# A change to a kernel

A Trainium2 kernel in raw Bass. Each change is traced through the code before it is run; then its result is given, and at the end why.

## The inputs

The reference program's inputs, by name, type and shape:

~~~text
x: float32 [8, 256, 512]
ctx_2048: float32 [8, 256, 512]
g_xattn: float32 [2]
g_ffn: float32 [2]
L0_xattn_w: float32 [512]
L0_xattn_u: float32 [512]
L0_ffn_W1: float32 [2048, 512]
L0_ffn_W2: float32 [512, 2048]
L0_ffn_W3: float32 [2048, 512]
L1_xattn_time_decay: float32 [512]
L1_xattn_time_first: float32 [512]
L1_ffn_gate_w: float32 [8, 512]
L1_ffn_w1: float32 [8, 1024, 512]
L1_ffn_w2: float32 [8, 512, 1024]
L1_ffn_w3: float32 [8, 1024, 512]
~~~

## The kernel

This version passes the check below. Parts that the changes do not touch are left out, as marked.

~~~python
import collections
import itertools
from contextlib import ExitStack
import concourse.bass as bass
from concourse import mybir
F32 = mybir.dt.float32
F16 = mybir.dt.float16
I32 = mybir.dt.int32
ALU = mybir.AluOpType
ACT = mybir.ActivationFunctionType
AX = mybir.AxisListType.X
P = 128
BATCH, T, D = 8, 256, 512
TOK = BATCH * T
NT = 512
NG = TOK // NT
NB = NT // T
C = D // P
W = C * NT
H = 2048
J = H // P
E, I = 8, 1024
IC = I // P
TILES = NT // P
EPS = 1e-5
JITTER2 = 0.02
SW = 256.0
# ... lines 28 to 35 stand in the diff
LIST = E * TOK + SPARE + AHEAD * P
EXPERT = 2 * C * I + IC * D
U = NT
EU = EXPERT // U
UP_PIECES = C * I // U
NU = E * EU
RING = 4
QUEUES = 2
ADD, SUB, MUL, MAXO = ALU.add, ALU.subtract, ALU.mult, ALU.max
# ... lines 45 to 49 left out
STEPS = [("stats", 0, 0), ("r0", 0, 3), ("newton", 1, 0), ("norm", 1, 2), ("kT0", 2, 1), ("e0", 2, 2), ("k0", 2, 3),
         ("kT1", 3, 1), ("e1", 3, 2), ("k1", 3, 3), ("ln", 4, 1), ("den", 4, 2), ("rec", 4, 3), ("num", 5, 2), ("mix", 6, 2),
         ("yT0", 8, 0), ("add0", 8, 0), ("yT1", 8, 1), ("add1", 9, 0), ("r2", 9, 2), ("newton2", 9, 2), ("norm2", 10, 1),
         ("xh", 10, 3)]
TAIL = {"pre": [("xl", 11, 0)],
        "post": [("xT0", 11, 0), ("kt0", 11, 0), ("xl", 11, 0), ("xT1", 11, 1), ("kt1", 11, 2), ("last", 12, 0), ("raw", 12, 0)]}
EARLY = {"stats": (1, 0), "r0": (1, 1), "newton": (1, 3), "norm": (1, 3)}
# ... lines 57 to 62 stand in the diff
            ("h", 1), "yT1", "add1", "r2", "newton2", ("w", 1), "norm2", ("h", 2), "xT0", "xh0", "xl0", "xT1", "xh1",
            "xl1", ("h", 3)]
QORDER = [u for k, u in (x for x in PROLOGUE if isinstance(x, tuple)) if k == "q"]
LATE = {1: 2, 2: 3, 3: 4, 5: 5, 6: 6, 7: 7}
EPILOGUE = [("post", NG - 1, s) for s, _, _ in STEPS + TAIL["post"]] + [("post", NG - 1, s) for s, _ in GATE_STEPS]
# ... lines 68 to 73 left out
def steps_beside(g, j, place):
    n, found = J * g + j, []
    for kind, gb in BRANCHES:
        if (kind, gb) in FIRST:
            steps = [(s,) + EARLY.get(s, (d, at)) if (kind, gb) == ("pre", 1) else (s, d, at) for s, d, at in STEPS + TAIL[kind]]
# ... lines 79 to 84 stand in the diff
    return list(range(first, first + UNITS[g][j]))
LEND, LENT, GIVEN = max(LATE), 26, 30
MORE = 2
def unit_places():
    done = list(itertools.accumulate(n for row in UNITS for n in row))
    last = [-1] * RING + [done[LEND] - 1] * MORE + [done[GIVEN] - 1] * MORE
    uses, places = [0] * (RING + 2 * MORE), []
    for u in range(NU):
# ... lines 93 to 96 left out
        places.append((k, uses[k], last[k]))
        uses[k], last[k] = uses[k] + 1, u
    return places
PLACES = unit_places()
# ... lines 101 to 107 stand in the diff
            order += steps_beside(g, j, 0) + steps_beside(g, j, 1)
# ... lines 109 to 115 stand in the diff
            return ctx.enter_context(nc.sbuf_tensor(name, shape, dt))
        def sem(name):
            return ctx.enter_context(nc.semaphore(name))
        xn_rows = nc.dram_tensor("xn_rows", (TOK + P, 2 * D), F16).ap()
        e16 = nc.dram_tensor("e16", (NU * P, 2 * U), F16).ap()
        row_list = nc.dram_tensor("row_list", (LIST, 2), I32).ap()
        weights = sb("weights", [P, 2 * EXPERT], F32)
        w16 = weights[:, :].bitcast(F16)
        wj = w16.rearrange("p (j w s n) -> p j w s n", j=J, w=3, s=2)
        X = sb("X", [P, NG, TILES, D], F32)
        V = sb("V", [P, W], F32)
        A1 = sb("A1", [P, W], F32)
        E1 = sb("E1", [P, W], F32)
# ... lines 129 to 131 left out
        raw = sb("raw", [P, RING, U], F32)
        halves = sb("halves", [P, RING, 2, U], F16)
        hs = sb("hs", [P, 2, 2, NT], F16)
# ... lines 135 to 144 left out
        ones1 = sb("ones1", [P, P], F16)
        gw = sb("gw", [P, C, E], F32)
        entry = sb("entry", [P, 2, TOK // P, 2], I32)
        ebs = sb("ebs", [P, E], F32)
        dsc = sb("dsc", [P, E], F32)
        blk = sb("blk", [P, 16], F32)
# ... lines 151 to 155 left out
        r4 = [sb(f"r4_{n}", [P, TILES], F32) for n in range(4)]
        a16 = sb("a16", [P, 2, TILES, E], F16)
        cum = sb("cum", [P, E], F32)
        pos = sb("pos", [P, 2, TOK // P], I32)
        cnt = sb("cnt", [P, 6, E], F32)
# ... lines 161 to 170 stand in the diff
        HBANKS = [2, 3, 4, 5, 0, 1]
        side = PS[:, S0:S0 + 2, :].rearrange("p b n -> p (b n)")
        names = """const_in hot_in idn_in gains_th dec_ready eu_ready zeroed
            w_hi w_lo q_bf q_hi q_lo had_out had_hi had_lo spare_in
            v_in stats_done r0_done newton_done norm_done side_full e1_done scan_done den_done ln_done rec_done
            y_done y2_done add_done xh_done xl_done kt_done raw_done xrh_done xrl_done
# ... lines 177 to 182 stand in the diff
        xs_in = [sem(f"xs_in{n}") for n in range(2)]
        w_in = [sem(f"w_in{n}") for n in range(2)]
        q_in = [sem(f"q_in{n}") for n in range(4)]
        wl = [sem(f"expert_in{n}") for n in range(QUEUES)]
        unit_in = [sem(f"unit_in{n}") for n in range(RING + 2 * MORE)]
        unit_out = [sem(f"unit_out{n}") for n in range(RING + 2 * MORE)]
        idx_s = [sem(f"idx_in{n}") for n in range(AHEAD)]
        row_s = [sem(f"rows_in{n}") for n in range(AHEAD)]
        rowT = [sem(f"rows_turned{n}") for n in range(TURNS)]
# ... lines 192 to 199 stand in the diff
        later = lambda t, c: seq(t, c)[:, :, 1:T]
        before = lambda t, c: seq(t, c)[:, :, 0:T - 1]
        half = lambda t, a: t[:, :].rearrange("p (c a t) -> p c a t", c=C, t=T)[:, :, a, :]
        xr = SQ[:, :].bitcast(F16).rearrange("p (i s d) -> p i s d", i=TILES, s=2)
        flat = lambda t: t.rearrange("p r n -> p (r n)")
# ... lines 205 to 211 left out
        def q_dst(u, h):
            return wj[:, bass.ds(u, 4, 4), 2, h, :]
        four = lambda t: t.rearrange("p (j d) -> p j d", d=D)
        raws = [raw[:, k, :] for k in range(RING)] + [X[:, g, i, :] for g in (3, 0) for i in range(MORE)]
        pairs = ([halves[:, k, :, :] for k in range(RING)] +
# ... lines 217 to 223 stand in the diff
        xTf = [xsv[:, n * 2 * D:(n + 1) * 2 * D].rearrange("p (c n) -> p c n", n=P) for n in range(TURNS)]
        sil = [A1[:, 0:I], A1[:, I:2 * I]]
        aTb = [SQ[:, n * I:(n + 1) * I].bitcast(F16) for n in range(2)] + [xsv[:, (2 + n) * 2 * I:(3 + n) * 2 * I] for n in range(2)]
        aTt = [t.rearrange("p (c s n) -> p s c n", s=2, c=IC) for t in aTb]
        aTf = [t.rearrange("p (c n) -> p c n", n=P) for t in aTb]
        hid = [E1[:, n * I:(n + 1) * I].bitcast(F16).rearrange("p (c s n) -> p c s n", s=2, n=P) for n in range(2)]
# ... lines 230 to 235 stand in the diff
            sp.dma_start(gn[:, :], gains).then_inc(s["hot_in"], 16)
            sp.dma_start(xg(0), x_tm[0, :, :]).then_inc(x_in[0], 16)
            sp.dma_start(idn[:, :], ident).then_inc(s["idn_in"], 16)
            def load_q(u):
                sp.dma_start(qstage[u], w2t[:, 4 * u:4 * u + 4, :].rearrange("p j d -> p (j d)")).then_inc(q_in[u], 16)
# ... lines 241 to 244 left out
            sp.dma_start(V[:, :], ctx_cm[0, :, :]).then_inc(s["v_in"], 16)
            sp.dma_start(wstage[0], w13[0, :, :]).then_inc(w_in[0], 16)
            for t, a in CONSTS:
                sp.dma_start(t, a).then_inc(s["const_in"], 16)
# ... lines 249 to 279 left out
            for u in range(NU):
                if u in due:
                    to_channels(due[u])
                sp.wait_ge(s["unit_lo"], u + 1)
                sp.dma_start(e16[u * P:(u + 1) * P, :].rearrange("p (s n) -> p s n", s=2), pairs[PLACES[u][0]]).then_inc(unit_out[PLACES[u][0]], 16)
                load_units(u)
                if u == lent:
                    for k in range(RING, RING + MORE):
                        sp.wait_ge(unit_out[k], 16 * USES[k])
# ... lines 289 to 310 stand in the diff
                gp.wait_ge(s["spare_in"], 48)
                gp.wait_ge(s["pos_done"], g + 1)
                gp.wait_ge(s["const_in"], 16 * len(CONSTS))
                for i in range(g * TILES, (g + 1) * TILES):
                    for k in range(2):
                        gp.indirect_dma_start(row_list, bass.IndirectOffsetOnAxis(ap=pos[:, k, i:i + 1], axis=0),
                                              entry[:, k, i, :], None).then_inc(s["scat_done"], 16)
            roots = [0]
            def root(kind, g, second):
                n = 2 * branch_index(kind, g) + second
                gp.wait_ge(s["stats_done"], 2 * n + 2)
                gp.wait_ge(s["newton_done"], n)
                roots[0] += 1
                gp.tensor_scalar(rt[:, 0, :], mv[:, :, 1], EPS, None, ADD).then_inc(s["gchain"], 1)
                gp.wait_ge(s["gchain"], roots[0])
                gp.tensor_tensor(rt[:, 0, :], rt[:, 0, :], eps[:, 1:2].to_broadcast([P, TILES]), ALU.pow).then_inc(s["r0_done"], 1)
            gp.wait_ge(s["zeroed"], 1)
            root("pre", 0, 0)
            root("pre", 0, 1)
            for g in range(NG):
                for j in range(J):
                    for place in range(4):
# ... lines 333 to 344 stand in the diff
            gp.wait_ge(s["x3_out"], 16 * NG)
            for k in range(RING + MORE, RING + 2 * MORE):
                gp.wait_ge(unit_out[k], 16 * USES[k])
            def first_row(i):
                return gp.value_load(table[0:1, 2, bass.ds(i, 1)], min_val=0, max_val=LIST - P)
            def load_list(i, n, k):
                gp.dma_start(idxt[:, k, :], row_list[bass.ds(first_row(i), P), :]).then_inc(idx_s[k], 16)
            def load_out_list(i, par):
                gp.dma_start(outl[:, par, :], row_list[bass.ds(first_row(i), P), :]).then_inc(out_s[par], 16)
            def gather(i, n, k):
                gp.wait_ge(idx_s[k], 16 * n)
                gp.sem_inc(s["gathers"], 1)
                gp.indirect_dma_start(grow[k], None, xn_rows, bass.IndirectOffsetOnAxis(ap=idxt[:, k, 0:1], axis=0)).then_inc(row_s[k], 16)
            def add_out(i, n, par, last=False):
                if not (isinstance(i, int) and i == 0):
                    gp.wait_ge(ysto[1 - par], 16 * (n - 1 + par))
                    gp.sem_inc(s["gathers"], 1)
                if not last:
                    load_out_list(i + 1, 1 - par)
                gp.wait_ge(s["y_ready"], i + 2)
                gp.sem_inc(s["gathers"], 1)
                gp.indirect_dma_start(out, bass.IndirectOffsetOnAxis(ap=outl[:, par, 0:1], axis=0), yt[par], None, compute_op=ADD).then_inc(ysto[par], 16)
            load_list(0, 1, 0)
            load_list(1, 1, 1)
            gather(0, 1, 0)
            for i in range(2, AHEAD):
# ... lines 371 to 376 stand in the diff
                        gp.wait_ge(rowT[(k - 1) % TURNS], 16 * (AHEAD // TURNS * (n - 1) + (k - 1) // TURNS + 1))
                    gather(i + AHEAD - 1, n + (k > 0), (k + AHEAD - 1) % AHEAD)
                    gp.wait_ge(row_s[k], 16 * n)
                    gp.sem_inc(s["gathers"], 1)
                    load_list(i + AHEAD, n + 1, k)
                add_out(i, (AHEAD // 2) * (n - 1) + k // 2 + 1, k % 2, last)
# ... lines 383 to 396 left out
        def _(act):
            chain = [0]
            def link(ins):
                chain[0] += 1
                ins.then_inc(s["achain"], 1)
                act.wait_ge(s["achain"], chain[0])
# ... lines 403 to 526 left out
            for item in PROLOGUE:
                if isinstance(item, str):
                    run("pre", 0, item)
                elif item[0] != "b":
                    {"w": w_high, "q": q_high, "h": had_high}[item[0]](item[1])
# ... lines 532 to 540 stand in the diff
                act.dma_start_transpose(xTf[k % TURNS], grow[k]).then_inc(rowT[k % TURNS], 16)
            def block(i, n, k):
                par = k % 2
                act.wait_ge(s["h1_done"], i + 1)
                act.wait_ge(s["act_done"], i + 1)
                act.activation(sil[0], h1, ACT.Silu, scale=1.0 / (SW * SX)).then_inc(s["sil_done"], 1)
                if not (isinstance(i, int) and i + TURNS - 1 >= SLOTS):
                    if not (isinstance(i, int) and i == 0):
                        act.wait_ge(s["up_done"], i + 1)
                    turn_rows(i + TURNS - 1, n + (k + TURNS - 1) // AHEAD + 1, (k + TURNS - 1) % AHEAD)
                act.wait_ge(s["act_done"], i + 2)
                if not (isinstance(i, int) and i < 2):
                    act.wait_ge(hidT[(k - 2) % TURNS], 16 * (AHEAD // TURNS * n + (k - 2) // TURNS + 1))
                act.activation(hid[par][:, :, 0, :], act8, ACT.Copy).then_inc(s["aT_used"], 1)
                act.wait_ge(s["aTl_done"], i + 1)
                if not (isinstance(i, int) and i < TURNS):
# ... lines 557 to 562 stand in the diff
            for k in range(AHEAD):
                block(k, 0, k)
            rounds = SLOTS // AHEAD
# ... lines 566 to 571 left out
        def _(ve):
            chain = [0]
            def link(ins):
                chain[0] += 1
                ins.then_inc(s["vchain"], 1)
                ve.wait_ge(s["vchain"], chain[0])
# ... lines 578 to 611 left out
            def run(kind, g, step):
# ... lines 613 to 672 left out
                elif step in ("gate1", "gate1b"):
# ... lines 674 to 677 left out
                    mx1, mx2, w_, sm = (t[:, :] for t in r4)
# ... lines 679 to 698 left out
                    ve.tensor_tensor(f, oh1, oh2, ADD).then_inc(s["d_done"], 1)
                    ve.wait_ge(s["d_done"], g + 1)
                    for i in range(TILES):
# ... lines 702 to 707 stand in the diff
                    ve.wait_ge(s["ex_done"], g + 1)
                    for k, (d, keep) in enumerate(((d1, keep1), (d2, keep2))):
                        link(ve.tensor_tensor(d, d, keep, MUL))
# ... lines 711 to 713 left out
                elif step == "ranked":
                    ve.wait_ge(s["side_full"], FILLS.index((kind, g, "rank")) + 1)
                    rk = side[:, 0:TILES * E].rearrange("p (i e) -> p i e", e=E)
                    wide_i = lambda t: t.rearrange("p (o e) -> p o e", o=1).to_broadcast([P, TILES, E])
                    _, oh1, oh2, _, _, _, _, _, f, tmp = (t[:, :, :] for t in q)
                    link(ve.tensor_tensor(f, rk, wide_i(ebs[:, :]), ADD))
                    for k, oh in enumerate((oh1, oh2)):
                        link(ve.tensor_tensor(tmp, oh, f, MUL))
                        link(ve.tensor_reduce(r4[3][:, :], tmp, AX, ADD))
                        ins = ve.tensor_copy(pos[:, k, g * TILES:(g + 1) * TILES], r4[3][:, :])
# ... lines 724 to 749 left out
                ve.scalar_tensor_tensor(pairs[PLACES[u][0]][:, 1, :], raws[PLACES[u][0]], SW, pairs[PLACES[u][0]][:, 0, :], MUL, SUB).then_inc(s["unit_lo"], 1)
# ... lines 751 to 757 left out
                ve.scalar_tensor_tensor(sg[:, n % 2, :], sg[:, n % 2, :], SH / (SW * SX), bank(BBANK), MUL, MUL).then_inc(s["hid_done"], 1)
# ... lines 759 to 772 left out
            def resid(g):
                ve.wait_ge(s["down_done"], J * (g + 1))
                o = PS[:, OUT0:OUT0 + TILES, :].rearrange("p b n -> p (b n)")
                ve.scalar_tensor_tensor(xg(g), o, sc[:, 2:3], xg(g), MUL, ADD).then_inc(s["resid_done"], 1)
                ve.wait_ge(s["resid_done"], g + 1)
            for item in PROLOGUE:
                if isinstance(item, str):
                    run("pre", 0, item)
                else:
                    {"b": butterflies, "w": w_low, "q": q_low, "h": had_low}[item[0]](item[1])
# ... lines 783 to 794 stand in the diff
            link(ve.memset(cnt[:, 3, :], 1.0))
            link(ve.tensor_tensor_scan(cnt[:, 2, :], cnt[:, 3, :], cnt[:, 1, :], 0.0, MUL, ADD))
            link(ve.tensor_scalar(cnt[:, 4, :], cnt[:, 2, :], 1.0, None, ADD))
            link(ve.tensor_copy(starts[:, :], cnt[:, 4, :]))
            sno3 = sno[:, :].rearrange("p (s o) -> p s o", o=1).to_broadcast([P, COLS, E])
# ... lines 800 to 810 stand in the diff
            link(ve.tensor_scalar(sl[:, 3, :], sl[:, 0, :], 16.0 * (EU // 2 // QUEUES), 16.0 * (UP_PIECES // QUEUES), MUL, ADD))
            link(ve.tensor_copy(table[:, 3, :], sl[:, 3, :]))
            link(ve.tensor_scalar(sl[:, 1, :], sl[:, 0, :], 1.0, None, ALU.is_equal))
            for e in range(3, E, 2):
# ... lines 815 to 821 stand in the diff
                if not (isinstance(i, int) and i == 0):
                    ve.wait_ge(s["aT_used"], i)
                    ve.wait_ge(s["aTl_done"], i)
                ve.scalar_tensor_tensor(sil[1], sil[0], SH / (SW * SX), h3, MUL, MUL).then_inc(s["act_done"], 1)
            def hidden_low(i, par):
                ve.wait_ge(s["aT_used"], i + 1)
                ve.tensor_tensor(hid[par][:, :, 1, :], act8, hid[par][:, :, 0, :], SUB).then_inc(s["aTl_done"], 1)
            def evac_y(i, n, par):
                ve.wait_ge(s["slot_down"], i + 2)
                ve.wait_ge(out_s[par], 16 * n)
                ve.tensor_scalar(yt[par], bank(6 + par), outl_w[:, par, 1:2], None, MUL).then_inc(s["y_ready"], 1)
            ve.memset(cnt[:, 5, 0:1], 0.0).then_inc(s["act_done"], 1)
            ve.memset(cnt[:, 5, 1:2], 0.0).then_inc(s["y_ready"], 1)
            def block(i, n, par):
                hidden(i)
                if not (isinstance(i, int) and i < 2):
                    if not (isinstance(i, int) and i < 4):
                        ve.wait_ge(ysto[par], 16 * (n - 1))
                    evac_y(i - 2, n, par)
# ... lines 841 to 850 stand in the diff
        @blockv.tensor
        def _(te):
            PAIRS = ((0, 0), (0, 1), (1, 0))
            def side_free(fill):
# ... lines 855 to 860 left out
                elif step in ("yT0", "yT1"):
                    te.wait_ge(s["add_done"], 2 * b + a + 1)
                elif step == "last":
# ... lines 864 to 869 stand in the diff
                    te.wait_ge(s["kt_done"], 2 * g + a + 1)
            def run(kind, g, step):
                if (kind, g, step) not in FILLS:
                    return
                b, fill, a = branch_index(kind, g), FILLS.index((kind, g, step)), 2 * int(step.endswith("1"))
                side_free(fill)
                if step in ("kT0", "kT1", "xT0", "xT1"):
                    te.wait_ge(s["idn_in"], 16)
                    te.wait_ge(s["norm_done"], 2 * b + (step[0] == "x") + 1)
                    for c in (a, a + 1):
                        for i in range(TILES):
                            ins = te.transpose(bank(S0 + c - a)[:, i * P:(i + 1) * P], A1[:, i * D + c * P:i * D + (c + 1) * P], idn[:, :])
                elif step in ("yT0", "yT1"):
                    te.wait_ge(s[("y_done", "y2_done")[a // 2]], b + 1)
                    for i in (a, a + 1):
                        for c in range(C):
                            ins = te.transpose(bank(S0 + i - a)[:, c * P:(c + 1) * P], ch(V, c)[:, i * P:(i + 1) * P], idn[:, :])
                elif step == "last":
                    te.wait_ge(s["kt_done"], 2 * g + 2)
                    te.wait_ge(s["const_in"], 16 * len(CONSTS))
# ... lines 890 to 895 stand in the diff
                        o = bank(S0)[:, i * E:(i + 1) * E]
                        te.matmul(o, tris[:, :], a16[:, 0, i, :], start=True, stop=False)
                        ins = te.matmul(o, ones1[:, :], a16[:, 1, i, :], start=False, stop=True)
                ins.then_inc(s["side_full"], 1)
            def up(g, j):
                n = J * g + j
                for bk, w, sem_, free in ((ABANK, 0, "a_done", "sil1_done"), (BBANK, 1, "b_done", "hid_done")):
                    if n:
                        te.wait_ge(s[free], n)
                    for k, (a, b) in enumerate(PAIRS):
                        for c in range(C):
                            ins = te.matmul(bank(bk), wj[:, j, w, a, c * P:(c + 1) * P], xs[:, g % 2, b, c, :],
                                            start=(k == 0 and c == 0), stop=(k == 2 and c == C - 1))
                    ins.then_inc(s[sem_], 1)
            def down(g, j):
# ... lines 911 to 914 left out
                for i in range(TILES):
                    for k, (a, b) in enumerate(PAIRS):
                        ins = te.matmul(bank(OUT0 + i), hs[:, n % 2, b, i * P:(i + 1) * P], wj[:, j, 2, a, :],
                                        start=j == 0 and k == 0, stop=j == J - 1 and k == 2)
                ins.then_inc(s["down_done"], 1)
            for item in PROLOGUE:
                if isinstance(item, str):
                    run("pre", 0, item)
                elif item[0] == "h":
# ... lines 924 to 927 left out
                    for a in range(4):
                        if 4 * b + a >= 6:
                            te.wait_ge(s["had_lo"], 4 * b + a - 5)
                        for n, (k, half) in enumerate((k, half) for k in range(4) for half in range(2)):
                            sign = bin(a & k).count("1") % 2
                            ins = te.matmul(bank(HBANKS[(4 * b + a) % 6]), hads[:, sign, :], wj[:, 4 * b + k, 2, half, :], start=(n == 0), stop=(n == 7))
                        ins.then_inc(s["had_out"], 1)
            te.wait_ge(s["had_lo"], 16)
            for g in range(NG):
                for j in range(J):
# ... lines 938 to 948 left out
                    for step in steps_beside(g, j, 1):
                        run(*step)
# ... lines 951 to 969 stand in the diff
                te.wait_ge(rowT[k], 16 * n)
                if not (isinstance(i, int) and i == 0):
                    te.wait_ge(s["sil_done"], i)
                for n in range(2 * I // NT):
                    if n == I // NT:
                        te.wait_ge(s["act_done"], i + 1)
                    for c in range(C):
                        for m, (b, a) in enumerate(ROWS_FIRST):
                            ins = te.matmul(bank(n), xTt[k][:, b, c, :], weights_of(off, 2 * I // NT * c + n, a),
                                            start=(c == 0 and m == 0), stop=(c == C - 1 and m == 2))
                    if n == I // NT - 1:
                        ins.then_inc(s["h1_done"], 1)
                ins.then_inc(s["up_done"], 1)
            def experts_down(i, n, k, loads, off, after=None):
# ... lines 984 to 988 left out
                for c in range(IC):
                    for m, (b, a) in enumerate(ROWS_FIRST):
                        ins = te.matmul(bank(6 + k % 2), aTt[k][:, b, c, :], weights_of(off, 2 * C * I // U + c, a),
# ... lines 992 to 997 left out
            def block(i, n, k, last=False):
                first, need = isinstance(i, int) and i < 2, []
                if not first:
                    need_down, off_down = load_need(i - 2), load_off(i - 2)
                if not last:
                    off_up = load_off(i + 1)
                if not first:
                    experts_down(i - 2, n + (k - 2) // TURNS, (k - 2) % TURNS, need_down, off_down,
                                 lambda: None if last else need.append(load_need(i + 1)))
                elif not last:
                    need.append(load_need(i + 1))
                if not last:
                    experts_up(i + 1, n + (k + 1) // TURNS, (k + 1) % TURNS, need[0], off_up)
# ... lines 1011 to 1021 left out
def kernel(**inputs):
# ... lines 1023 to 1037 left out
    lower = np.arange(P)
# ... lines 1039 to 1041 left out
    arrays = {
# ... lines 1043 to 1055 left out
        "ones16": np.ones((P, P), np.float16),
        "tok_id": np.stack([np.broadcast_to(lower[:, None] + P * np.arange(TOK // P), (2, P, TOK // P)).transpose(1, 0, 2),
                            np.zeros((P, 2, TOK // P), np.int64)], 3).astype(np.int32),
# ... lines 1059 to 1064 stand in the diff
    }
    arrays = {k: np.ascontiguousarray(v) for k, v in arrays.items()}
    nc = bacc.Bacc("TRN2", target_bir_lowering=False, num_devices=1)
# ... lines 1068 to 1072 left out
~~~

## The check

Each version is built for the chip and then run in the instruction-level simulator with its race detector on. The run must end, and the outputs must be finite and agree with the reference within bounds. A version can fail by a data race, a semaphore race, a deadlock, NaN or inf, wrong values, a read of memory that it has not written, or a refusal by the build. The simulator fills memory that was never written with NaN and refuses most reads of bytes that still belong to an earlier tile.

## Change 1, to the kernel above

~~~diff
--- before.py
+++ after.py
@@ -28,8 +28,9 @@
 SX = 64.0
 SH = 16.0
 U_TOP = 80.0
-SLOTS = 2 * TOK // P + E - 1
-SPARE = (SLOTS - 2 * TOK // P) * P
+FULL = 2 * (TOK - NT) // E // P
+SLOTS = 2 * TOK // P - FULL + E - 1
+SPARE = (E - 1) * P
 AHEAD = 8
 TURNS = 4
 COLS = SLOTS + AHEAD
@@ -57,6 +58,7 @@
 BRANCHES = [("pre", 0), ("pre", 1), ("pre", 2), ("post", 0), ("pre", 3), ("post", 1), ("post", 2), ("post", 3)]
 FIRST = {("pre", 1): -1, ("pre", 2): 9, ("post", 0): 19, ("pre", 3): 29, ("post", 1): 39, ("post", 2): 49}
 GATE_STEPS = [("gate1", 0), ("gate1b", 0), ("rank", 1), ("gate2", 0), ("ranked", 0)]
+CHOICE = [("total0", 63, 0), ("total", 63, 1), ("chosen", 63, 2)]
 GATES = {0: (31, 37, 38, 40, 40), 1: (51, 57, 58, 59, 59), 2: (61, 62, 62, 63, 63)}
 PROLOGUE = ["stats", "r0", "newton", "norm", ("b", 0), "kT0", "e0", "k0", "kT1", ("q", 0), "e1", "k1", ("b", 3), ("q", 3),
             ("b", 1), "den", "ln", ("q", 1), "rec", ("b", 2), ("q", 2), "num", ("w", 0), "mix", ("h", 0), "yT0", "add0",
@@ -79,6 +81,8 @@
             found += [(kind, gb, s) for s, d, at in steps if FIRST[kind, gb] + d == n and at == place]
         if kind == "post" and gb in GATES:
             found += [(kind, gb, s) for (s, p), at in zip(GATE_STEPS, GATES[gb]) if at == n and p == place]
+        if (kind, gb) == ("post", NG - 2):
+            found += [(kind, gb, s) for s, at, p in CHOICE if at == n and p == place]
     return found
 def chunk_units(g, j):
     first = sum(map(sum, UNITS[:g])) + sum(UNITS[g][:j])
@@ -101,7 +105,7 @@
 USES = collections.Counter(k for k, _, _ in PLACES)
 def bank_fills():
     def of(kind, step):
-        return step in ("kT0", "kT1", "yT0", "yT1", "xT0", "xT1", "rank", "last")
+        return step in ("kT0", "kT1", "yT0", "yT1", "xT0", "xT1", "rank", "last", "total")
     order = [("pre", 0, s) for s in PROLOGUE if isinstance(s, str)]
     for g in range(NG):
         for j in range(J):
@@ -109,7 +113,7 @@
     return [x for x in order + EPILOGUE if of(x[0], x[2])]
 FILLS = bank_fills()
 def build(nc, x_tm, ctx_cm, vecs, gains, w13, w2t, gate_t, ew, had, ident,
-          tri, ones16, tok_id, ebase, desc, blocks, slot_no, spare_rows, zero_rows, out):
+          tri, ones16, tok_id, ebase, desc, blocks, turn_of, slot_no, spare_rows, zero_rows, out):
     ctx = ExitStack()
     with ctx:
         def sb(name, shape, dt):
@@ -161,10 +165,17 @@
         cmp16 = sb("cmp16", [P, E, 16], F32)
         sl = sb("sl", [P, 4, COLS], F32)
         sle = E1[:, 0:COLS * E].rearrange("p (s e) -> p s e", e=E)
+        sle2 = E1[:, COLS * E:2 * COLS * E].rearrange("p (s e) -> p s e", e=E)
         table = sb("table", [P, 4, COLS], I32)
         idxt = sb("idxt", [P, AHEAD, 2], I32)
         outl = sb("outl", [P, 2, 2], I32)
         starts = sb("starts", [P, E], I32)
+        dmod = sb("dmod", [P, E, E], F32)
+        place_of = sb("place_of", [P, E, E], F32)
+        pick = sb("pick", [P, 5, E], F32)
+        cum16 = sb("cum16", [P, E], F16)
+        order = sb("order", [P, E + 1], I32)
+        idxf = sb("idxf", [P, FULL, 2], I32)
         PS = ctx.enter_context(nc.psum_tensor("PS", [P, 8, NT], F32))
         bank = lambda n: PS[:, n, :]
         ABANK, BBANK, OUT0, S0, S1 = 0, 1, 2, 6, 7
@@ -177,6 +188,7 @@
             a_done b_done sil1_done hid_done hh_done hl_done down_done resid_done
             x3_out xn_out d_done ex_done asg_done pos_done scat_done cum_done count_done table_done
             up_done act_done slot_down aT_used aTl_done unit_hi unit_lo h1_done turns
+            total_ready chosen full_h1 full_up full_sil full_act full_hi full_lo full_down full_y full_idx
             y_ready gathers sil_done vchain achain gchain""".split()
         s = {n: sem(n) for n in names}
         x_in = [sem(f"x_in{n}") for n in range(NG)]
@@ -192,8 +204,13 @@
         ysto = [sem(f"y_store{n}") for n in range(2)]
         out_s = [sem(f"out_in{n}") for n in range(2)]
         hidT = [sem(f"hidden_turned{n}") for n in range(TURNS)]
+        full_rows = [sem(f"full_rows{n}") for n in range(FULL)]
+        full_rowT = [sem(f"full_rows_turned{n}") for n in range(FULL)]
+        full_hidT = [sem(f"full_hidden_turned{n}") for n in range(FULL)]
+        full_sto = [sem(f"full_store{n}") for n in range(FULL)]
         entry_w = entry[:, :, :, :].bitcast(F32)
         outl_w = outl[:, :, :].bitcast(F32)
+        idxf_w = idxf[:, :, :].bitcast(F32)
         xg = lambda g: X[:, g, :, :].rearrange("p i d -> p (i d)")
         ch = lambda t, c, n=1: t[:, c * NT:(c + n) * NT]
         seq = lambda t, c: ch(t, c).rearrange("p (a t) -> p a t", t=T)
@@ -217,7 +234,7 @@
                  [X[:, g, MORE + i, :].bitcast(F16).rearrange("p (s n) -> p s n", s=2) for g in (3, 0) for i in range(MORE)])
         blockv = ctx.enter_context(nc.Block())
         CONSTS = [(hads[:, :, :], had), (tris[:, :], tri), (ones1[:, :], ones16),
-                  (entry[:, :, :, :], tok_id), (ebs[:, :], ebase), (dsc[:, :], desc), (blk[:, :], blocks),
+                  (entry[:, :, :, :], tok_id), (ebs[:, :], ebase), (dsc[:, :], desc), (blk[:, :], blocks), (dmod[:, :, :], turn_of),
                   (sno[:, :], slot_no), (gw[:, :, :], gate_t)]
         grow = [X[:, n // TILES, n % TILES, :].bitcast(F16) for n in range(AHEAD)]
         xsv = xs[:, :, :, :, :].rearrange("p g a c n -> p (g a c n)")
@@ -230,6 +247,12 @@
         hidf = [E1[:, n * I:(n + 1) * I].bitcast(F16) for n in range(2)]
         act8 = sil[1].rearrange("p (c n) -> p c n", n=P)
         yt = [V[:, n * D:(n + 1) * D] for n in range(2)]
+        full_row = [X[:, 2, n, :].bitcast(F16) for n in range(FULL)]
+        fsil = [flat(raw[:, 2 * n:2 * n + 2, :]) for n in range(2)]
+        fact8 = fsil[1].rearrange("p (c n) -> p c n", n=P)
+        fhidf = [halves[:, 2 * n:2 * n + 2, :, :].rearrange("p r s n -> p (r s n)") for n in range(2)]
+        fhid = [t.rearrange("p (c s n) -> p c s n", s=2, n=P) for t in fhidf]
+        fyt = [hs[:, n, :, :].rearrange("p s n -> p (s n)").bitcast(F32) for n in range(2)]
         @blockv.sync
         def _(sp):
             sp.dma_start(vec[:, :, :], vecs).then_inc(s["hot_in"], 16)
@@ -289,22 +312,31 @@
                     sp.dma_start(xg(3), x_tm[3, :, :]).then_inc(x_in[3], 16)
             for k in range(RING + 2 * MORE):
                 sp.wait_ge(unit_out[k], 16 * USES[k])
-            sp.wait_ge(s["down_done"], NG * J)
             pieces = EU // 2
             wreg = w16.rearrange("p (b c n) -> p b c n", b=2, c=pieces)
-            e16v = e16.rearrange("(e c u p) n -> e c p u n", e=E, c=pieces, u=2)
+            sp.wait_ge(s["chosen"], 1)
             for e in range(E):
+                if e < 2:
+                    sp.wait_ge(s["down_done"], NG * J - (J // 2 if e == 0 else 0))
                 if e == 2:
+                    sp.wait_ge(s["full_down"], FULL)
                     sp.wait_ge(s["table_done"], 1)
                 if e >= 2:
                     first = sp.value_load(starts[0:1, e - 2:e - 1], min_val=1, max_val=SLOTS + 1)
                     sp.wait_ge(s["up_done"], first)
+                base = sp.value_load(order[0:1, e:e + 1], min_val=0, max_val=(E - 1) * EU * P)
                 for c in range(pieces):
                     if e >= 2 and c == UP_PIECES:
                         sp.wait_ge(s["slot_down"], first)
                     if e * pieces + c >= QUEUES:
                         sp.wait_ge(wl[c % QUEUES], 16 * ((e * pieces + c) // QUEUES))
-                    sp.dma_start(wreg[:, e % 2, c, :].rearrange("p (u n) -> p u n", u=2), e16v[e, c, :, :, :]).then_inc(wl[c % QUEUES], 16)
+                    sp.dma_start(wreg[:, e % 2, c, :].rearrange("p (u n) -> p u n", u=2),
+                                 e16[bass.ds(base + c * 2 * P, 2 * P), :].rearrange("(u p) n -> p u n", u=2)).then_inc(wl[c % QUEUES], 16)
+                if e == 0:
+                    sp.wait_ge(s["b_done"], J * (NG - 1))
+                    for a in range(FULL):
+                        sp.wait_ge(full_rows[a], 16)
+                        sp.dma_start_transpose(xTf[a], full_row[a]).then_inc(full_rowT[a], 16)
         @blockv.gpsimd
         def _(gp):
             def scatter(g):
@@ -333,12 +365,28 @@
                         for kind, gb, step in steps_beside(g, j, place):
                             if step in ("r0", "r2"):
                                 root(kind, gb, step == "r2")
-                            if step == "ranked" and gb < NG - 2:
+                            if step == "ranked":
                                 scatter(gb)
             root("post", NG - 1, 0)
-            scatter(NG - 2)
+            def full_add(a):
+                gp.wait_ge(s["full_y"], a + 1)
+                gp.sem_inc(s["gathers"], 1)
+                gp.indirect_dma_start(out, bass.IndirectOffsetOnAxis(ap=idxf[:, a, 0:1], axis=0), fyt[a % 2], None, compute_op=ADD).then_inc(full_sto[a], 16)
+            gp.wait_ge(s["chosen"], 1)
+            gp.wait_ge(s["scat_done"], 16 * 2 * (TOK - NT) // P)
+            gp.sem_inc(s["gathers"], 1)
+            most = gp.value_load(order[0:1, E:E + 1], min_val=0, max_val=(E - 1) * TOK)
+            gp.dma_start(idxf[:, :, :], row_list[bass.ds(most, FULL * P), :].rearrange("(a p) o -> p a o", p=P)).then_inc(s["full_idx"], 16)
+            gp.wait_ge(s["xn_out"], 32 * (NG - 1))
+            gp.wait_ge(s["x3_out"], 16 * (NG - 1))
+            gp.wait_ge(s["full_idx"], 16)
+            gp.sem_inc(s["gathers"], 1)
+            for a in range(FULL):
+                gp.indirect_dma_start(full_row[a], None, xn_rows[0:TOK - NT, :], bass.IndirectOffsetOnAxis(ap=idxf[:, a, 0:1], axis=0)).then_inc(full_rows[a], 16)
             root("post", NG - 1, 1)
             scatter(NG - 1)
+            for a in range(FULL - 1):
+                full_add(a)
             gp.wait_ge(s["table_done"], 1)
             gp.wait_ge(s["scat_done"], 16 * 2 * TOK // P)
             gp.wait_ge(s["xn_out"], 32 * NG)
@@ -371,6 +419,9 @@
                 load_list(i, 1, i)
                 gather(i - 1, 1, i - 1)
             load_out_list(0, 0)
+            full_add(FULL - 1)
+            for a in range(FULL):
+                gp.wait_ge(full_sto[a], 16)
             def block(i, n, k, last=False):
                 if not last:
                     if not (isinstance(i, int) and i == 0):
@@ -532,9 +583,40 @@
             for g in range(NG):
                 for j in range(J):
                     chunk(g, j)
-            for step in EPILOGUE:
-                run(*step)
             h1 = PS[:, 0:2, :].rearrange("p b n -> p (b n)")
+            def full_silu(a):
+                act.wait_ge(s["full_h1"], a + 1)
+                act.wait_ge(s["full_act"], a)
+                if a == 0:
+                    act.wait_ge(s["unit_lo"], NU)
+                act.activation(fsil[0], h1, ACT.Silu, scale=1.0 / (SW * SX)).then_inc(s["full_sil"], 1)
+            def full_high(a):
+                act.wait_ge(s["full_act"], a + 1)
+                if a == 0:
+                    for k in range(RING):
+                        act.wait_ge(unit_out[k], 16 * USES[k])
+                if a >= 2:
+                    act.wait_ge(full_hidT[a - 2], 16)
+                    act.wait_ge(s["full_down"], a - 1)
+                act.activation(fhid[a % 2][:, :, 0, :], fact8, ACT.Copy).then_inc(s["full_hi"], 1)
+                act.wait_ge(s["full_lo"], a + 1)
+                if a == 0:
+                    act.wait_ge(s["b_done"], NG * J)
+                act.sem_inc(s["turns"], 1)
+                act.dma_start_transpose(aTf[2 + a % 2], fhidf[a % 2]).then_inc(full_hidT[a], 16)
+            def last(*steps):
+                for step in steps:
+                    run("post", NG - 1, step)
+            last("r0", "norm", "e0", "e1", "ln", "rec")
+            full_silu(0)
+            full_high(0)
+            last("r2")
+            full_silu(1)
+            last("norm2", "xh", "kt0", "kt1")
+            full_high(1)
+            last("gate1b")
+            full_silu(2)
+            full_high(2)
             def turn_rows(i, n, k):
                 act.wait_ge(row_s[k], 16 * n)
                 act.sem_inc(s["turns"], 1)
@@ -557,6 +639,7 @@
                     act.wait_ge(s["slot_down"], i + 2 - TURNS)
                 act.sem_inc(s["turns"], 1)
                 act.dma_start_transpose(aTf[k % TURNS], hidf[par]).then_inc(hidT[k % TURNS], 16)
+            act.wait_ge(s["full_down"], FULL)
             act.wait_ge(s["xn_out"], 32 * NG)
             for k in range(TURNS - 1):
                 turn_rows(k, 1, k)
@@ -702,6 +785,27 @@
                         link(ve.tensor_copy(a16[:, 1, i, :], cum[:, :]))
                         tt(cum[:, :], cum[:, :], q[8][:, i, :], ADD)
                     ve.tensor_copy(a16[:, 0, :, :], f).then_inc(s["asg_done"], 1)
+                elif step == "total0":
+                    ve.tensor_copy(cum16[:, :], cum[:, :]).then_inc(s["total_ready"], 1)
+                elif step == "chosen":
+                    ve.wait_ge(s["side_full"], FILLS.index((kind, g, "total")) + 1)
+                    count, tmp, one, base = (pick[:, n, :] for n in range(4))
+                    mx, w_, first = (r4[n][:, 0:1] for n in (0, 2, 3))
+                    wide_k = lambda t: t.rearrange("p (o e) -> p o e", o=1).to_broadcast([P, E, E])
+                    link(ve.tensor_copy(count, side[:, 0:E]))
+                    link(ve.tensor_reduce(mx, count, AX, MAXO))
+                    link(ve.tensor_scalar(tmp, count, mx, None, ALU.is_equal))
+                    link(ve.tensor_tensor(tmp, tmp, dsc[:, :], MUL))
+                    link(ve.tensor_reduce(w_, tmp, AX, MAXO))
+                    link(ve.tensor_scalar(one, dsc[:, :], w_, None, ALU.is_equal))
+                    link(ve.tensor_tensor(tmp, one, ebs[:, :], MUL))
+                    link(ve.tensor_reduce(first, tmp, AX, ADD))
+                    link(ve.tensor_scalar(place_of[:, :, :], dmod[:, :, :], first, None, ALU.is_equal))
+                    link(ve.tensor_tensor(cmp16[:, :, 0:E], place_of[:, :, :], wide_k(ebs[:, :]), MUL))
+                    link(ve.tensor_reduce(base, cmp16[:, :, 0:E], AX, ADD))
+                    link(ve.tensor_scalar(tmp, base, float(EU * P) / TOK, None, MUL))
+                    link(ve.tensor_copy(order[:, 0:E], tmp))
+                    ve.tensor_copy(order[:, E:E + 1], base[:, 0:1]).then_inc(s["chosen"], 1)
                 elif step == "gate2":
                     d1, d2, keep1, keep2 = (t[:, :, :] for t in q[4:8])
                     sm = r4[3][:, :]
@@ -783,12 +887,50 @@
             for g in range(NG):
                 for j in range(J):
                     chunk(g, j)
+            h3 = PS[:, 2:4, :].rearrange("p b n -> p (b n)")
+            def full_hidden(a):
+                ve.wait_ge(s["full_sil"], a + 1)
+                ve.wait_ge(s["full_up"], a + 1)
+                ve.wait_ge(s["full_hi"], a)
+                ve.wait_ge(s["full_lo"], a)
+                ve.scalar_tensor_tensor(fsil[1], fsil[0], SH / (SW * SX), h3, MUL, MUL).then_inc(s["full_act"], 1)
+            def full_low(a):
+                ve.wait_ge(s["full_hi"], a + 1)
+                ve.tensor_tensor(fhid[a % 2][:, :, 1, :], fact8, fhid[a % 2][:, :, 0, :], SUB).then_inc(s["full_lo"], 1)
+            def full_out(a):
+                ve.wait_ge(s["full_down"], a + 1)
+                ve.wait_ge(s["full_idx"], 16)
+                if a >= 2:
+                    ve.wait_ge(full_sto[a - 2], 16)
+                ve.tensor_scalar(fyt[a % 2], bank(4 + a % 2), idxf_w[:, a, 1:2], None, MUL).then_inc(s["full_y"], 1)
+            def last(*steps):
+                for step in steps:
+                    run("post", NG - 1, step)
             resid(NG - 1)
-            for step in EPILOGUE:
-                run(*step)
+            last("stats", "newton", "k0", "k1", "den", "num", "mix")
+            full_hidden(0)
+            last("add0")
+            full_low(0)
+            last("add1", "newton2", "xl")
+            full_hidden(1)
+            full_low(1)
+            last("raw", "gate1", "gate1b")
+            full_out(0)
+            last("gate2", "ranked")
             ve.tensor_copy(a16[:, 0, 0, :], cum[:, :]).then_inc(s["cum_done"], 1)
+            full_hidden(2)
+            full_low(2)
+            full_out(1)
             ve.wait_ge(s["count_done"], 1)
-            link(ve.tensor_copy(cnt[:, 0, :], bank(S1)[:, 0:E]))
+            link(ve.tensor_copy(cnt[:, 5, :], bank(S1)[:, 0:E]))
+            total3 = cnt[:, 5, :].rearrange("p (o e) -> p o e", o=1).to_broadcast([P, E, E])
+            link(ve.tensor_tensor(cmp16[:, :, 0:E], place_of[:, :, :], total3, MUL))
+            link(ve.tensor_reduce(cnt[:, 0, :], cmp16[:, :, 0:E], AX, ADD))
+            link(ve.tensor_scalar(cnt[:, 0, 0:1], cnt[:, 0, 0:1], float(-FULL * P), None, ADD))
+            base, step_ = pick[:, 3, :], pick[:, 4, :]
+            link(ve.tensor_scalar(base[:, 0:1], base[:, 0:1], float(FULL * P), None, ADD))
+            link(ve.tensor_tensor(step_[:, 0:E - 1], base[:, 1:E], base[:, 0:E - 1], SUB))
+            link(ve.tensor_scalar(step_[:, E - 1:E], base[:, E - 1:E], -1.0, float(E * TOK), MUL, ADD))
             wide16 = cnt[:, 0, :].rearrange("p (e o) -> p e o", o=1).to_broadcast([P, E, 16])
             link(ve.tensor_tensor(cmp16[:, :, :], wide16, blk[:, :].rearrange("p (o j) -> p o j", o=1).to_broadcast([P, E, 16]), ALU.is_gt))
             link(ve.tensor_reduce(cnt[:, 1, :], cmp16[:, :, :], AX, ADD))
@@ -800,11 +942,14 @@
             cum3 = cnt[:, 2, :].rearrange("p (o e) -> p o e", o=1).to_broadcast([P, COLS, E])
             link(ve.tensor_tensor(sle[:, :, :], sno3, cum3, ALU.is_ge))
             link(ve.tensor_reduce(sl[:, 0, :], sle[:, :, :], AX, ADD))
+            step3 = step_.rearrange("p (o e) -> p o e", o=1).to_broadcast([P, COLS, E])
+            link(ve.tensor_tensor(sle2[:, :, :], sle[:, :, :], step3, MUL))
+            link(ve.tensor_reduce(sl[:, 3, :], sle2[:, :, :], AX, ADD))
             link(ve.tensor_tensor(sle[:, :, :], sle[:, :, :], cum3, MUL))
             link(ve.tensor_reduce(sl[:, 1, :], sle[:, :, :], AX, MAXO))
             link(ve.tensor_tensor(sl[:, 2, :], sno[:, :], sl[:, 1, :], SUB))
             link(ve.tensor_scalar(sl[:, 2, :], sl[:, 2, :], float(P), None, MUL))
-            link(ve.scalar_tensor_tensor(sl[:, 2, :], sl[:, 0, :], float(TOK), sl[:, 2, :], MUL, ADD))
+            link(ve.scalar_tensor_tensor(sl[:, 2, :], sl[:, 3, :], base[:, 0:1], sl[:, 2, :], ADD, ADD))
             link(ve.tensor_copy(table[:, 2, :], sl[:, 2, :]))
             link(ve.tensor_scalar(sl[:, 0, :], sl[:, 0, :], float(E - 1), None, ALU.min))
             link(ve.tensor_copy(table[:, 0, :], sl[:, 0, :]))
@@ -815,7 +960,7 @@
                 link(ve.scalar_tensor_tensor(sl[:, 1, :], sl[:, 0, :], float(e), sl[:, 1, :], ALU.is_equal, ADD))
             link(ve.tensor_scalar(sl[:, 1, :], sl[:, 1, :], float(2 * EXPERT), None, MUL))
             ve.tensor_copy(table[:, 1, :], sl[:, 1, :]).then_inc(s["table_done"], 1)
-            h3 = PS[:, 2:4, :].rearrange("p b n -> p (b n)")
+            full_out(2)
             def hidden(i):
                 ve.wait_ge(s["sil_done"], i + 1)
                 ve.wait_ge(s["up_done"], i + 2)
@@ -841,10 +986,11 @@
                 hidden_low(i, par)
             for i in range(4):
                 block(i, i // 2, i % 2)
-            with ve.Fori(2, (SLOTS - 1) // 2, 1) as m:
+            with ve.Fori(2, SLOTS // 2, 1) as m:
                 for par in range(2):
                     block(2 * m + par, m, par)
-            block(SLOTS - 1, (SLOTS - 1) // 2, 0)
+            for i in range(SLOTS // 2 * 2, SLOTS):
+                block(i, i // 2, i % 2)
             for i in (SLOTS - 2, SLOTS - 1):
                 ve.wait_ge(ysto[i % 2], 16 * (i // 2))
                 evac_y(i, i // 2 + 1, i % 2)
@@ -864,6 +1010,8 @@
                     te.wait_ge(s["raw_done"], g + 1)
                 elif step == "rank":
                     te.wait_ge(s["pos_done"], g + 1)
+                elif step == "total":
+                    te.wait_ge(s["chosen"], 1)
                 elif kind == "pre":
                     te.wait_ge(s["xl_done"], 2 * g + a + 1)
                 else:
@@ -890,6 +1038,9 @@
                     for i in range(TILES):
                         for c in range(C):
                             ins = te.matmul(bank(S0)[:, i * E:(i + 1) * E], ch(E1, c)[:, i * P:(i + 1) * P], gw[:, c, :], start=(c == 0), stop=(c == C - 1))
+                elif step == "total":
+                    te.wait_ge(s["total_ready"], 1)
+                    ins = te.matmul(bank(S0)[:, 0:E], ones1[:, :], cum16[:, :], start=True, stop=True)
                 elif step == "rank":
                     te.wait_ge(s["asg_done"], g + 1)
                     for i in range(TILES):
@@ -951,19 +1102,73 @@
                     if n:
                         down((n - 1) // J, (n - 1) % J)
             down(NG - 1, J - 1)
-            for step in EPILOGUE:
-                run(*step)
+            ROWS_FIRST = ((0, 0), (0, 1), (1, 0))
+            xTt = [t.rearrange("p (s c) n -> p s c n", s=2) for t in xTf]
+            def weights_of(off, unit, half):
+                return w16[:, bass.ds(off + (2 * unit + half) * U, U)]
+            def full_up(a, *banks):
+                for n in banks:
+                    if a == 0 and n == 0:
+                        for queue in wl:
+                            te.wait_ge(queue, 16 * UP_PIECES // QUEUES)
+                        te.wait_ge(s["sil1_done"], NG * J)
+                        te.wait_ge(s["hid_done"], NG * J)
+                        te.wait_ge(s["resid_done"], NG)
+                    if n == 0:
+                        te.wait_ge(full_rowT[a], 16)
+                        te.wait_ge(s["full_sil"], a)
+                    if n == I // NT:
+                        te.wait_ge(s["full_act"], a)
+                    for c in range(C):
+                        for m, (b, h) in enumerate(ROWS_FIRST):
+                            ins = te.matmul(bank(n), xTt[a][:, b, c, :], weights_of(0, 2 * I // NT * c + n, h),
+                                            start=(c == 0 and m == 0), stop=(c == C - 1 and m == 2))
+                    if n == I // NT - 1:
+                        ins.then_inc(s["full_h1"], 1)
+                    if n == 2 * I // NT - 1:
+                        ins.then_inc(s["full_up"], 1)
+            def full_down(a, part):
+                if part == 0:
+                    for queue in wl:
+                        te.wait_ge(queue, 16 * (EU // 2) // QUEUES)
+                    te.wait_ge(full_hidT[a], 16)
+                    if a >= 2:
+                        te.wait_ge(s["full_y"], a - 1)
+                for c in range(part * IC // 2, (part + 1) * IC // 2):
+                    for m, (b, h) in enumerate(ROWS_FIRST):
+                        ins = te.matmul(bank(4 + a % 2), aTt[2 + a % 2][:, b, c, :], weights_of(0, 2 * C * I // U + c, h),
+                                        start=(c == 0 and m == 0), stop=(c == IC - 1 and m == 2))
+                if part == 1:
+                    ins.then_inc(s["full_down"], 1)
+            def last(*steps):
+                for step in steps:
+                    run("post", NG - 1, step)
+            last("kT0", "kT1")
+            full_up(0, 0, 1, 2, 3)
+            last("yT0")
+            full_up(1, 0)
+            last("yT1")
+            full_up(1, 1, 2, 3)
+            last("xT0")
+            full_down(0, 0)
+            last("xT1")
+            full_down(0, 1)
+            last("last")
+            full_up(2, 0, 1)
+            last("rank")
+            full_up(2, 2, 3)
             te.wait_ge(s["cum_done"], 1)
             te.wait_ge(s["pos_done"], NG)
             te.matmul(bank(S1)[:, 0:E], ones1[:, :], a16[:, 0, 0, :], start=True, stop=True).then_inc(s["count_done"], 1)
+            for a in range(1, FULL):
+                full_down(a, 0)
+                full_down(a, 1)
+            te.wait_ge(s["full_sil"], FULL)
+            te.wait_ge(s["full_act"], FULL)
             te.wait_ge(s["table_done"], 1)
             te.sem_inc(s["slot_down"], 1)
             te.sem_inc(s["up_done"], 1)
             load = lambda row, i, top: te.value_load(table[0:1, row, bass.ds(i, 1)], min_val=0, max_val=top)
-            ROWS_FIRST = ((0, 0), (0, 1), (1, 0))
-            xTt = [t.rearrange("p (s c) n -> p s c n", s=2) for t in xTf]
-            def weights_of(off, unit, half):
-                return w16[:, bass.ds(off + (2 * unit + half) * U, U)]
             def experts_up(i, n, k, loads, off):
                 for queue in wl:
                     te.wait_ge(queue, loads)
@@ -1059,6 +1264,7 @@
         "ebase": wide(TOK * np.arange(E), np.float32),
         "desc": wide(E - np.arange(E), np.float32),
         "blocks": wide(P * np.arange(16), np.float32),
+        "turn_of": np.broadcast_to(TOK * ((lower[:E] - lower[:E, None]) % E), (P, E, E)).astype(np.float32),
         "slot_no": wide(np.arange(COLS), np.float32),
         "spare_rows": np.stack([TOK + np.arange(LIST) % P, np.zeros(LIST, np.int64)], 1).astype(np.int32).reshape(P, 2 * LIST // P),
         "zero_rows": np.zeros((P, D), np.float32),
~~~

### Trace

1. Hunks in order.
 - Constants: FULL = 2*1536//8//128 = 3, SLOTS = 32-3+7 = 36 (was 39), SPARE = 896, COLS = 44.
 - Schedule: total0/total/chosen at chunk 63, places 0/1/2, and "total" joins FILLS.
 - Buffers: sle2, dmod, place_of, pick, cum16, order, idxf. Eleven named semaphores and four lists of 3.
 - Views: full_row in X[:,2], fsil in raw, fhid in halves, fyt in hs.
 - SP: expert loads in turned order, the first one early, plus three row transposes.
 - gp: scatter(2) moves into the loop; idxf load, three gathers, full_add.
 - ACT, VE, TE: the epilogue is interleaved with full_* work on banks 0-5.
 - VE: turned counts, new row starts, even slot tail. Host: turn_of.

2. Is `cum` complete at total0? GATES[2] puts gate1b at 62 and ranked at 63 place 0, and total0 is appended after them. So cum holds groups 0-2. Per-partition counts are at most 12, exact in fp16. The ones matmul writes bank 6 after side_free has waited pos_done 3. The next fill, kT0 of post 3, waits `s["chosen"], 1`, so VE's read of `side` is covered.

3. chosen: dsc is 8-e, so the maximum picks the lowest tied expert e*. dmod[k,e] = 2048*((e-k)%8), so place_of row k marks (e*+k)%8 and base[k] is 2048 times that. order is base*3072/2048 = 1.5*base, exact, at most 21504 = (E-1)*EU*P. Each dependent operation goes through link. Every reader of order waits chosen.

4. Are 384 rows always available? 3072 assignments over 8 experts give a maximum of at least 384, and the ranks of groups 0-2 precede those of group 3. So idxf holds only tokens below 1536. gp waits scat_done 16*24 = 384 beforehand, and scatter(3) comes later on gp, after full_idx. The slice `xn_rows[0:TOK - NT, :]` matches.

5. Could xn_out 96 or x3_out 48 be met partly by group 3's stores? Those need add0/add1 of post 3. VE runs add0 after full_hidden(0), which needs full_up, full_rowT, full_rows and hence these very waits. Group 3's residual stores follow causally; no mixed increments.

6. Weights: wreg half 0 is j 0..7. SP waits down_done 64-8 = 56, that is down(3,7). Half 1 waits 64. Expert 2 waits full_down 3. TE's needs are 16*8/2 = 64 for the up pieces and 16*12/2 = 96 for the down pieces, matching wl. Row ranges end at 21504+2816+256 = 24576 = NU*P.

7. xs: xTf[0..2] lie in columns 0..3071, the even-group half; SP waits b_done 48, the last use by group 2. aTf[2] and [3] cover 4096..8191, the odd half; ACT waits b_done 64. ACT's later turn_rows waits full_down 3, so neither area is overwritten while TE reads.

8. raw and halves: ACT waits unit_lo 192 before fsil and unit_out of all four ring places before fhid. For a=2, `full_hidT[a - 2]` and `s["full_down"], a - 1` protect fhid[0] and aTf[2]. fyt covers hs, whose last reader is down(3,15), before any full_down. For a=2 VE waits full_sto[0].

9. PSUM: full_up writes 0-3 after sil1_done, hid_done and resid_done. Bank 0 for a waits full_sil a; bank 2 waits full_act a. full_down uses 4 and 5, and a=2 waits full_y 1. Expert slots start after full_sil 3 and full_act 3. Side work keeps to 6 and 7. No bank is shared by two engines without a wait.

10. Is there a cycle? gp's root(post,3,0) needs VE stats, before VE full_hidden(0). ACT in full_high(0) waits full_lo 1; VE gives it after add0, which needs TE yT0, which needs mix: no ACT step later. VE xl needs ACT xh, behind full_silu(1), which needs TE full_up(1), after yT1 and add0. VE full_low(1) waits ACT full_hi 2 behind kt0/kt1; TE's xT0, full_down(0), xT1 need only full_hidT[0] and kt0. TE rank needs gate1b. VE full_out(1) needs full_down 2, which TE issues after cum_done; VE has already raised it. VE full_out(2) waits full_sto[0], issued by gp after scatter(3). The chain closes. Whether the left-out run bodies place any step on an engine whose list omits it cannot be seen.

11. Table: starting from base[0]+384, the steps telescope to base[k], and past the last expert to 16384. At least 29 blocks remain, so slot 43 gives 16384+14*128 = 18176 = LIST-P. Blocks: 3712/128+7 = 36 = SLOTS. sle2 uses E1 352..703, free once the gate logits are consumed.

12. Tail: VE runs 0-3, Fori m=2..17 covers 4..35, then range(36,36) is empty. Final evac 34 waits ysto[0] 272 (adds 0..32: 17) and out_s 288 (18 loads); 35 waits ysto[1] 272. The gp, ACT and TE remainder loops are partly left out; ACT's dynamic turns reach 34 < 36.

13. Do the full_adds race on `out`? Their three sets belong to one expert, so tokens are distinct; all stay below 1536, whose residual rows are covered by x3_out 48. Group 3's residual store may still be in flight but targets rows from 1536. A detector that charged an indirect write with the whole of `out` would object; however, the scatters into unsliced row_list already run unordered among themselves on gp. add_out starts after all full_sto.

14. SP's row transposes 1 and 2 and ACT's full_hidT[0] are different streams; ACT does not wait for full_rowT[1] or [2]. The Trainium skill's DMA page states that two transposing streams in flight silently corrupt both outputs on the chip. Memory ranges are disjoint and all data waits are present, so an ordinary access race is not shown; it matters only if the simulator models the crossbar.

15. Space: new tensors take 256+256+160+16+36+24 = 748 bytes per partition, partly offset by COLS shrinking; the total cannot be formed. The 23 new semaphores leave the visible count under the 256 on the core, of which some are reserved. Operands: matmul fp16 to fp32 PSUM, and gp touches only SBUF and DRAM.

16. Weighing: no wrong index, missing wait on shared bytes or cycle emerged. The riskiest access is the gather into X[:,2], closed by `gp.wait_ge(s["x3_out"], 16 * (NG - 1))` and xn_out. Residual risks are the unordered `out` writes under a coarse detector and the two transposing streams. The forecast is a pass.

Verdict before the run: it passes the check (chance of passing: 66 in 100).

### Result

The version failed with a data race.

~~~text
RaceCondition: Serialization hazard (transpose DMA then transpose DMA): the earlier instruction completes at semaphore $242 >= 16 and engine Activation has only waited for $242 >= 0 when the current instruction issues; two descriptor streams (different issuing engines or SWDGE queues) may have crossbar transposes in flight at the same time. On trn2 both complete with status ok while whole source rows can land in the wrong columns of both destinations. Make that engine wait for the value the earlier instruction completes at, its full completion count: a smaller count, or waiting only until the earlier instruction has issued, is not enough.
Earlier instruction:
I-799 :  SP DmaTransposeAnt wait:S[full_rows1]>=16 out=[dt.float16@xs_set+1024:[[8192, 128], [128, 8], [1, 128]]] in=[dt.float16@X_set+9216:[[16384, 128], [1, 1024]]] tile_src_rows=16 tile_src_cols=128  update:S[full_rows_turned1]+=16
Current instruction:
I-4282 : ACT DmaTransposeAnt out=[dt.float16@xs_set+4096:[[8192, 128], [128, 16], [1, 128]]] in=[dt.float16@halves_set:[[4096, 128], [1, 2048]]] tile_src_rows=16 tile_src_cols=128  update:S[full_hidden_turned0]+=16
~~~

## Trying a fix

Step 14 found this fault: SP's `full_rows_turned1` transpose (I-799, $242) may be in flight when ACT issues its `full_hidden_turned0` transpose (I-4282). ACT needs all of SP's full counts before its first transpose; `full_rowT[2]` has the same gap.

~~~diff
--- before.py
+++ after.py
@@ -602,4 +602,6 @@
                 act.wait_ge(s["full_lo"], a + 1)
                 if a == 0:
+                    for t in full_rowT:
+                        act.wait_ge(t, 16)
                     act.wait_ge(s["b_done"], NG * J)
                 act.sem_inc(s["turns"], 1)
~~~

ACT reaches its first transpose only after all three SP transposes reach 16, and its later ones follow in the same stream. SP needs only the three gathers, issued before gp's `root("post", NG - 1, 1)`, and `b_done` 48, so the wait closes no cycle. No space or semaphore is added. The remaining risk is a hidden fault, chiefly `full_add` writing unsliced `out` beside group 3's residual store. Chance of passing: 77 in 100.

The patched version passed the check.

The pass confirms that the added waits close the reported fault and no cycle; the patched version was not run on a chip. The patch cures the fault. It gives up the overlap of row transposes 1 and 2 with ACT's first hidden transpose. The forecast's "SP needs only the three gathers" and `b_done` 48 is false: SP also waits for `unit_out`, `chosen`, `down_done` 56 and earlier loads in `wl`.

## Why change 1 failed

The deciding rule is in the message and on the Trainium skill's DMA page: a later stream's first transpose must wait for the earlier stream's full completion count. Disjoint destinations do not help.

Before the change, the expert slots' row and hidden transposes both came from ACT, in `turn_rows` and `block`, so they shared one stream. The change put its row transposes on SP and its hidden ones on ACT.

That page reports silent corruption of both destinations, measured on trn2, so overlapping transfers can give wrong results there.

The trace in hindsight. Step 14 held the real fault and dropped it. It cited the silent corruption, then said "it matters only if the simulator models the crossbar" because the memory ranges are disjoint. That treated the hazard as a memory overlap and leaned, without grounds, towards a race check that does not cover it. The page it had just cited asks for a completion wait and makes no exception for disjoint addresses, so the finding should have decided the forecast. Step 16 listed it as a residual risk instead.

Step 14 was also short by one pair: row transpose 2 is unordered with `full_high(1)` too, because ACT places that before `full_silu(2)`, the first ACT step that depends on `full_up(2, 0, 1)`. The patched version's waits, placed before ACT's first hidden transpose, cover this pair as well.

Step 10's "need only `full_hidT[0]` and kt0" is false as well: `xT0` and `xT1` also wait for `norm_done`, and `full_down(0, 0)` waits for both `wl` queues. These waits close no cycle, so they did not decide the run.

Step 16's "missing wait on shared bytes" was the wrong test. The ranges of step 7 hold, but they settle overwriting, not stream exclusivity. Step 16's other residual risk, the `out` writes under a coarse detector, did not show: the patched version passed with them unchanged.

To carry over. When a change adds DMA transposes, or gathers with transpose, on a second descriptor stream, check that the later stream's first transpose waits, directly or through a chain, for the full completion count of every earlier transpose of the other stream, even where source and destination bytes are disjoint.
